# A change to a kernel

A Trainium2 kernel in raw Bass. Each change is traced through the code before it is run; then its result is given, and at the end why.

## The inputs

From the reference program:

~~~python
kernel_name = 'mk_early_fusion_embed_d1_tok_img768_r4_48d7e0'
~~~

The reference program's inputs, by name, type and shape:

~~~text
x: float32 [64, 3, 224, 224]
x_txt: int32 [64, 128]
L0_tok_conv_w: float32 [192, 3, 16, 16]
L0_tok_conv_b: float32 [192]
L0_tok_pos_table: float32 [1024, 192]
L0_txt_emb: float32 [50257, 192]
L0_attn_W_in: float32 [192, 768]
L0_attn_W_x: float32 [384, 80]
L0_attn_W_dt: float32 [48, 384]
L0_attn_b_dt: float32 [384]
L0_attn_A_log: float32 [384, 16]
L0_attn_D_skip: float32 [384]
L0_attn_W_out: float32 [384, 192]
L0_attn_gamma: float32 [192]
L0_attn_beta: float32 [192]
L0_ffn_w_fc: float32 [768, 192]
L0_ffn_b_fc: float32 [768]
L0_ffn_w_proj: float32 [192, 768]
L0_ffn_b_proj: float32 [192]
L0_ffn_alpha_e: float32 [3]
L0_ffn_alpha_r: float32 [3]
~~~

## The kernel

This version passes the check below. Parts that the changes do not touch are left out, as marked.

~~~python
from contextlib import ExitStack
import concourse.bass as bass
from concourse import mybir
F32 = mybir.dt.float32
BF16 = mybir.dt.bfloat16
I32 = mybir.dt.int32
ALU = mybir.AluOpType
ACT = mybir.ActivationFunctionType
AX = mybir.AxisListType
P = 128
BANK = 512
PATCH = 16
EPS = 1e-5
EMBED_CHOICES = (96, 144, 192)
RATIO_CHOICES = (2, 3, 4)
NO_ROW = 1 << 20
AHEAD = {"P": 2, "T": 2, "M": 6, "X": 2, "D": 3}
BEHIND = {"O": 2, "U": 2, "F": 6, "G": 2}
ORDER = (["P0", "P1", "T0", "T1", "O0", "O1"] + [f"M{m}" for m in range(6)] + ["X0", "X1", "U0", "U1"]
         + ["D0", "D1", "D2"] + [f"F{m}" for m in range(6)] + ["G0", "G1"])
WORK = 3
PAIRS = 16
UNITS = 12
RING = 4
class Batch:
    def __init__(self, o, it=None):
        self.o, self.it, self.par = o, it, o % 2
    def plus(self, k):
        return Batch(self.o + k, self.it)
    def index(self):
        return self.o if self.it is None else self.it * 2 + self.o
    def count(self, per, n):
        c = per * self.o + n
        if self.it is None:
            return max(c, 0)
        assert c >= 0
        return self.it * (2 * per) + c
    def pair_count(self, per):
        c = per * (self.o // 2)
        if self.it is None:
            return max(c, 0)
        assert c >= 0
        return self.it * per + c
def rows_of_slot(s, j):
    quad, halves = ((j // 3 + 1, (1, 2)), (j // 3 + 1, (3,)), (j // 3 + 2, (0,)))[j % 3]
    if quad < UNITS // 3:
        return [(s.batch, 4 * quad + i) for i in halves] if s.scan else []
    return [(s.batch.plus(1), 4 * (quad - UNITS // 3) + i) for i in halves] if s.ahead else []
class Step:
    def __init__(self, batch, first, ahead=True, scan=True, behind=True):
        self.batch, self.ahead, self.scan, self.behind = batch, ahead, scan, behind
        kinds = (AHEAD if ahead else {}) | (BEHIND if behind else {})
        self.items = {x: first + i for i, x in enumerate(x for x in ORDER if x[0] in kinds)}
        self.first, self.end = first, first + len(self.items)
    def work(self, item, it="own"):
        n = self.items[item] if isinstance(item, str) else self.first - item
        it = self.batch.it if isinstance(it, str) else it
        uses = n // WORK
        return n % WORK, uses if it is None else it * (2 * len(ORDER) // WORK) + uses
def wait(eng, sem, value):
    if not (isinstance(value, int) and value <= 0):
        eng.wait_ge(sem, value)
def build(nc, img_d, txt_d, convw_d, convb_d, pos_d, posid_d, emb_d, win_d, wx_d, wdt_d, bdt_d, alog_d, dskip_d,
          wout_d, gamma_d, beta_d, wfcT_d, bfc_d, wprojT_d, bproj_d, ae_d, ar_d, out_d):
    NB, _, KT, NPATCH = img_d.shape
    NTXT = txt_d.shape[1]
    NTOK, C = out_d.shape[1:]
    DI, NS = alog_d.shape
    R = wdt_d.shape[0]
    H = wfcT_d.shape[1]
    V = emb_d.shape[0]
    TP = NPATCH // 2
    TOK = [(0, TP), (TP, TP), (NPATCH, NTXT)]
    KD = DI // P
    KH = H // P
    CH = C // 2
    NQ = 4
    QS = NS // NQ
    IMGW = KT * NPATCH + P - TP + (NPATCH - 2 * TP)
    assert NTXT == P and KD == 3 and NQ * KD == UNITS and NQ * 4 == PAIRS and 2 * CH == C and NB % 2 == 0
    with ExitStack() as ctx:
        def sb(name, shape, dt=F32):
            return ctx.enter_context(nc.sbuf_tensor(name, shape, dt))
        def sem(name):
            return ctx.enter_context(nc.semaphore(name))
        y_ps = ctx.enter_context(nc.psum_tensor("y_ps", [P, KD, BANK], F32))
        row_ps = ctx.enter_context(nc.psum_tensor("row_ps", [P, 2, BANK], F32))
        work = [ctx.enter_context(nc.psum_tensor(f"work{i}", [P, BANK], F32)) for i in range(WORK)]
        ident = sb("ident", [P, P])
# ... lines 90 to 92 left out
        w_in = sb("w_in", [CH, 2, 2 * DI])
        w_dt_rows = sb("w_dt_rows", [P, KD, R])
        w_bc = sb("w_bc", [P, KD, 3, 2 * NS])
        w_dt = sb("w_dt", [R, DI])
        b_dt = sb("b_dt", [P, KD])
        d_skip = sb("d_skip", [P, KD])
        A = sb("A", [P, KD, NS])
        d_diag = sb("d_diag", [P, KD, P])
        w_out = sb("w_out", [P, KD, C])
        gamma = sb("gamma", [P, C])
# ... lines 103 to 114 left out
        h_post = sb("h_post", [P, 3, C])
        x_post = sb("x_post", [P, 3, C])
        res = sb("res", [P, 3, C])
# ... lines 118 to 123 left out
        mv = sb("mv", [P, 3, 3, 2])
        veps = sb("veps", [P, 3, 3])
        rstd = sb("rstd", [P, 3, 3])
        xT = sb("xT", [CH, 2, NTOK])
        x2T = sb("x2T", [CH, 2, NTOK])
        th = sb("th", [P, 2 * KD, NTOK])
        xz = sb("xz", [P, 2, 2 * KD, NTOK])
        dt_rows = sb("dt_rows", [R, NTOK])
# ... lines 132 to 140 left out
        w_bc3 = w_bc[:, :, :, :].rearrange("p k a n -> p k (a n)")
# ... lines 142 to 154 left out
        posted = sem("posted")
        stat_done = [sem(f"stat_done{i}") for i in range(3)]
        mv_done = [sem(f"mv_done{i}") for i in range(3)]
        veps_done = [sem(f"veps_done{i}") for i in range(3)]
        rstd_done = [sem(f"rstd_done{i}") for i in range(3)]
        xn_done = sem("xn_done")
        th_done = sem("th_done")
        bc_hi = sem("bc_hi")
        bc_left = sem("bc_left")
        bc_q = sem("bc_q")
        bc_lo = sem("bc_lo")
        abs_done = sem("abs_done")
        sp_act = sem("sp_act")
        sp_fix = sem("sp_fix")
        dt_done = sem("dt_done")
        u_done = sem("u_done")
        rows_mm = sem("rows_mm")
        rows_out = sem("rows_out")
        dA_done = sem("dA_done")
        dBx_done = sem("dBx_done")
        scan_done = sem("scan_done")
        prod_done = sem("prod_done")
        ysum_done = sem("ysum_done")
        y_read = sem("y_read")
        normed = sem("normed")
        scaled = sem("scaled")
        h2_done = sem("h2_done")
        xn2_done = sem("xn2_done")
        h2b_done = sem("h2b_done")
        weights_in = sem("weights_in")
        vectors_in = sem("vectors_in")
# ... lines 186 to 190 left out
        act_prep = sem("act_prep")
        pe_prep = sem("pe_prep")
        PRE = Step(Batch(-1), 0, scan=False, behind=False)
        FIRST = Step(Batch(0), PRE.end, behind=False)
        def odd(it):
            return Step(Batch(1, it), FIRST.end)
        def even(it):
            return Step(Batch(2, it), odd(it).end)
        LOOPS = NB // 2 - 1
        after = FIRST.end + LOOPS * 2 * len(ORDER)
        LAST = Step(Batch(NB - 1), after, ahead=False)
        POST = Step(Batch(NB), LAST.end, ahead=False, scan=False)
        assert FIRST.end % WORK == 0
        def run(eng, step):
            step(PRE)
            step(FIRST)
            with eng.Fori(0, LOOPS) as it:
                step(odd(it))
                step(even(it))
            step(LAST)
            step(POST)
        def wait_filled(eng, s, item):
            bank, uses = s.work(item)
            wait(eng, filled[bank], uses + 1)
            return work[bank]
        def wait_drained(eng, s, item):
            bank, uses = s.work(item)
            wait(eng, drained[bank], uses + 1)
        def wait_alone(eng, sem, value):
            if isinstance(value, int):
                wait(eng, sem, value)
            else:
                value = eng.to_reg(value)
                eng.wait_ge(dve_prep, ALL_DVE)
                eng.wait_ge(sem, value)
        def drains(s, item):
            return drained[s.work(item)[0]]
        E = 32
        NE = E * NTXT
# ... lines 230 to 238 left out
        wx_raw = th[:, 0, 0:KD * (R + 2 * NS)].rearrange("p (k n) -> p k n", k=KD)
# ... lines 240 to 247 left out
        G = Bq[:, :, :, :].rearrange("p a n t -> p (a n t)")[:, 0:3 * H].rearrange("p (i h) -> p i h", i=3)
# ... lines 249 to 251 left out
        def _(sp):
            sp.wait_ge(pool_prep, 1)
            for half in range(2):
                q = slice(64 * half, 64 * half + 64)
                sp.dma_start(txt[q, :], txt_d).then_inc(txt_loaded, 16)
                sp.dma_start(padded[q, 64 + 64 * half:64 + NTXT], txt_d[:, 0:NTXT - 64 * half]).then_inc(txt_loaded, 16)
            sp.wait_ge(dve_prep, 1)
            for b in range(2):
                sp.dma_start(img[:, b, 0:KT * NPATCH], img_d[b].rearrange("p k t -> p (k t)")).then_inc(img_in[b], 16)
            sp.dma_start(convw[:], convw_d).then_inc(weights_in, 16)
            sp.dma_start(w_in[:], win_d.rearrange("(k p) n -> p k n", k=2)).then_inc(weights_in, 16)
            sp.dma_start(wx_raw, wx_d.rearrange("(k p) n -> p k n", p=P)).then_inc(weights_in, 16)
            sp.dma_start(w_dt[:], wdt_d).then_inc(weights_in, 16)
            sp.dma_start(w_out[:], wout_d.rearrange("(k p) n -> p k n", p=P)).then_inc(weights_in, 16)
            sp.dma_start(w0[:], wfcT_d.rearrange("(k p) n -> p k n", k=2)).then_inc(weights_in, 16)
            sp.dma_start(w1[:], wprojT_d.rearrange("(k p) n -> p k n", p=P)).then_inc(weights_in, 16)
            sp.dma_start(A[:], alog_d.rearrange("(k p) n -> p k n", p=P)).then_inc(weights_in, 16)
            sp.wait_ge(dve_prep, TOPS)
            sp.dma_start(best[0:64, 1, :], best[64:128, 0, :]).then_inc(top_in, 16)
            def load(c, s, it):
                bank, uses = s.work("P1", it)
                wait(sp, filled[bank], uses + 1)
                sp.dma_start(img[:, c.par, 0:KT * NPATCH], img_d[c.index()].rearrange("p k t -> p (k t)"))\
                  .then_inc(img_in[c.par], 16)
            def store(c, s, it):
                for g in range(2):
                    bank, uses = s.work(f"G{g}", it)
                    wait(sp, drained[bank], uses + 1)
                sp.dma_start(out_d[c.index(), 0:NPATCH, :].rearrange("(t p) c -> p t c", p=TP),
                             obuf[0:TP, c.par, 0:2, :]).then_inc(out_stored[c.par], 16)
                sp.dma_start(out_d[c.index(), NPATCH:NTOK, :], obuf[:, c.par, 2, :])\
                  .then_inc(out_stored[c.par], 16)
            load(Batch(2), PRE, None)
            load(Batch(3), FIRST, None)
            with sp.Fori(0, NB // 2 - 2) as it:
                for o in range(2):
                    s = (odd, even)[o](it)
                    store(Batch(o, it), s, it)
                    wait_alone(sp, out_stored[o], it * 32 + 32)
                    load(Batch(4 + o, it), s, it)
            for b in range(NB - 4, NB - 2):
                it = b // 2
                s = (odd, even)[b % 2](0)
                store(Batch(b), s, it)
            store(Batch(NB - 2), LAST, None)
            store(Batch(NB - 1), POST, None)
            for q in range(2):
                sp.wait_ge(out_stored[q], 32 * (NB // 2))
        @block.gpsimd
        def _(pool):
            prep = [0]
            def link(ins):
                ins.then_inc(pool_prep, 1)
                prep[0] += 1
                pool.wait_ge(pool_prep, prep[0])
# ... lines 307 to 339 left out
            def norm(b, which):
                wait_alone(pool, mv_done[which], b.count(3, 3))
                nc.gpsimd.tensor_scalar(veps[:, which, :], mv[:, which, :, 1], EPS, None, ALU.add)\
                    .then_inc(veps_done[which], 1)
                pool.wait_ge(veps_done[which], b.count(1, 1))
                nc.gpsimd.tensor_tensor(rstd[:, which, :], veps[:, which, :], minus_half[:], ALU.pow)\
                    .then_inc(rstd_done[which], 1)
            def step(s):
                a, c = s.batch.plus(1), s.batch.plus(-1)
                for j in range(UNITS):
                    if j == 0 and s.ahead:
                        wait_alone(pool, txt_copied, a.count(1, 0))
                        nc.gpsimd.tensor_copy(txt_row[:], row_table[:, bass.ds(a.index(), 1)]).then_inc(row_ready, 1)
                        nc.gpsimd.memset(txt_tok[:], NO_ROW).then_inc(row_ready, 1)
                        nc.gpsimd.memset(txt_emb[:], 0.0).then_inc(row_ready, 1)
                        wait_alone(pool, row_ready, a.count(3, 3))
                        pool.indirect_dma_start(txt_tok[:], None, txt_d.rearrange("b (t o) -> (b t) o", o=1),
                                                bass.IndirectOffsetOnAxis(ap=txt_row[:, 0:1], axis=0),
                                                bounds_check=NB * NTXT - 1, oob_is_err=False).then_inc(tok_in, 16)
                    if j == 0 and s.behind:
                        wait_drained(pool, s, 2)
                        wait_drained(pool, s, 1)
                        wait(pool, xn_done, c.count(3, 3))
                        nc.gpsimd.tensor_tensor(h_post[:], h[:, c.par], beta[:, None, :].broadcast_to([P, 3, C]),
                                                ALU.add).then_inc(posted, 1)
                        nc.gpsimd.tensor_copy(x_post[:], xn[:, c.par]).then_inc(posted, 1)
                    if j == 0 and s.ahead:
                        wait_alone(pool, tok_in, a.count(16, 16))
                        pool.indirect_dma_start(txt_emb[:], None, emb_d,
                                                bass.IndirectOffsetOnAxis(ap=txt_tok[:, 0:1], axis=0),
                                                bounds_check=V - 1, oob_is_err=False).then_inc(emb_in, 16)
                        pool.wait_ge(emb_in, a.count(16, 16))
                        wait_alone(pool, posted, a.plus(-2).count(2, 2))
                        nc.gpsimd.tensor_copy(h[:, a.par, 2, :], txt_emb[:]).then_inc(txt_copied, 1)
                    if j == 1 and s.ahead:
                        norm(a, 0)
                    if j == 3 and s.behind:
                        norm(c, 1)
                        norm(c, 2)
                        pool.wait_ge(h2_done, c.count(1, 1))
                        nc.gpsimd.tensor_tensor(h_post[:], res[:], b1[:, None, :].broadcast_to([P, 3, C]),
                                                ALU.add).then_inc(h2b_done, 1)
                    if j == 6 and s.ahead:
                        if s.behind:
                            wait_alone(pool, h2b_done, c.count(1, 1))
                        wait_alone(pool, bc_left, a.count(1, 1))
                        nc.gpsimd.tensor_copy(bc3[32:64, a.par], bc_rest[32:64, :]).then_inc(bc_lo, 1)
                        nc.gpsimd.tensor_copy(bc_mid[64:96, :], bc_rest[64:96, :]).then_inc(bc_q, 1)
                        pool.wait_ge(bc_q, a.count(1, 1))
                        nc.gpsimd.tensor_tensor(bc3[64:96, a.par], bc_rest[64:96, :], bc_mid[64:96, :],
                                                ALU.subtract).then_inc(bc_lo, 1)
                        pool.wait_ge(bc_lo, a.count(2, 2))
            run(pool, step)
        @block.scalar
        def _(act):
            act.wait_ge(weights_in, WEIGHTS)
            act.wait_ge(vectors_in, VECTORS)
            nc.scalar.activation(A[:], A[:], ACT.Exp).then_inc(act_prep, 1)
            act.wait_ge(act_prep, 1)
            nc.scalar.activation(A[:], A[:], ACT.Copy, scale=-1.0).then_inc(act_prep, 1)
            nc.scalar.activation(w_dt_rows[:], wx_raw[:, :, 0:R], ACT.Copy, scale=0.5).then_inc(act_prep, 1)
            for part in range(3):
                nc.scalar.activation(w_bc[:, :, part, :], wx_raw[:, :, R:R + 2 * NS], ACT.Copy, scale=0.5)\
                    .then_inc(act_prep, 1)
            nc.scalar.activation(w_out[:], w_out[:], ACT.Copy, scale=0.5).then_inc(act_prep, 1)
            act.wait_ge(act_prep, 7)
            act.wait_ge(dve_prep, ALL_DVE)
            nc.scalar.preload_act_table_set("exp_and_others")
            def decay(b, j):
                q, k, r = j // KD, j % KD, j % RING
                if j == 0:
                    act.wait_ge(dt_done, b.count(1, 1))
                wait(act, scan_done, b.count(UNITS, j + 1 - RING))
                for i in range(QS):
                    n = q * QS + i
                    last = nc.scalar.activation(dA[:, r, i, 1:NTOK], dt[:, b.par, k, 1:NTOK], ACT.Exp,
                                                scale=A[:, k, n:n + 1])
                last.then_inc(dA_done, 1)
            def rows(b, pair):
                q, kind, half = pair // 4, pair % 4 // 2, pair % 2
                act.wait_ge(rows_mm, b.count(PAIRS, pair + 1))
                wait(act, (dBx_done, prod_done)[kind], b.count(UNITS, KD * (q - 1)))
                dst = (Bq, Cq)[kind]
                nc.scalar.activation(dst[:, q % 2, 2 * half:2 * half + 2, :], row_ps[:, :, 0:NTOK], ACT.Copy)\
                    .then_inc(rows_out, 1)
            def step(s):
                a, c = s.batch.plus(1), s.batch.plus(-1)
                def tanh(names):
                    for m in names:
                        bank = wait_filled(act, s, f"M{m}")
                        nc.scalar.activation(th[:, m, :], bank[:, 0:NTOK], ACT.Tanh, scale=0.5).then_inc(th_done, 1)
                def gelu(names):
                    for m in names:
                        bank = wait_filled(act, s, f"F{m}")
                        nc.scalar.activation(gT[:, m, :], bank[:, 0:NTOK], ACT.Gelu_apprx_tanh, bias=b0[:, m:m + 1])\
                            .then_inc(drains(s, f"F{m}"), 1)
                def decay_of(n):
                    if n < UNITS:
                        if s.scan:
                            decay(s.batch, n)
                    elif s.ahead:
                        decay(a, n - UNITS)
                for j in range(UNITS):
# ... lines 443 to 458 left out
                    if j == 8:
                        if s.behind:
                            gelu(range(KH // 2, KH))
                        if s.ahead:
                            nc.scalar.preload_act_table_set("natural_log")
                            act.wait_ge(sp_act, a.count(3, 2))
                            nc.scalar.activation(dt[:, a.par], th[:, KD:2 * KD], ACT.Ln).then_inc(sp_act, 1)
                        nc.scalar.preload_act_table_set("exp_and_others")
                    if 1 <= j <= 5:
                        decay_of(j + 2)
                    if j == 2 and s.ahead:
                        for k in range(2):
                            bank = wait_filled(act, s, f"T{k}")
                            nc.scalar.activation(xT[:, k, :], bank[0:CH, 0:NTOK], ACT.Copy)\
                                .then_inc(drains(s, f"T{k}"), 1)
                    if j == 3 and s.ahead:
                        wait(act, sp_fix, a.count(2, 0))
                        tanh(range(0, 3))
                    if j == 4 and s.ahead:
                        tanh(range(3, 6))
                    if j == 5 and s.ahead:
                        bank = wait_filled(act, s, "X0")
                        nc.scalar.activation(dt_rows[:], bank[0:R, 0:NTOK], ACT.Copy).then_inc(drains(s, "X0"), 1)
                        bank = wait_filled(act, s, "X1")
                        nc.scalar.activation(bc3[:, a.par], bank[0:96, 0:NTOK], ACT.Copy).then_inc(bc_hi, 1)
                        wait(act, bc_lo, a.count(2, 0))
                        nc.scalar.activation(bc_rest[:], bank[0:96, 0:NTOK], ACT.Copy).then_inc(drains(s, "X1"), 1)
                    if j == 6:
                        for b, pair in pairs[0:1]:
                            rows(b, pair)
                        if s.behind:
                            for k in range(2):
                                bank = wait_filled(act, s, f"U{k}")
                                nc.scalar.activation(x2T[:, k, :], bank[0:CH, 0:NTOK], ACT.Copy)\
                                    .then_inc(drains(s, f"U{k}"), 1)
                        decay_of(8)
                        for b, pair in pairs[1:2]:
                            rows(b, pair)
                    if j == 6 and s.ahead:
                        for k in range(KD):
                            bank = wait_filled(act, s, f"D{k}")
                            nc.scalar.activation(th[:, k, :], bank[:, 0:NTOK], ACT.Abs, bias=b_dt[:, k:k + 1])\
                                .then_inc(abs_done, 1)
                            nc.scalar.activation(relu[:, k, :], bank[:, 0:NTOK], ACT.Relu, bias=b_dt[:, k:k + 1])\
                                .then_inc(drains(s, f"D{k}"), 1)
                        act.wait_ge(abs_done, a.count(3, 3))
                        nc.scalar.activation(th[:, 0:KD], th[:, 0:KD], ACT.Exp, scale=-1.0).then_inc(sp_act, 1)
                        act.wait_ge(sp_act, a.count(3, 1))
                        wait_drained(act, s, f"M{2 * KD - 1}")
                        nc.scalar.activation(th[:, KD:2 * KD], th[:, 0:KD], ACT.Identity, bias=1.0)\
                            .then_inc(sp_act, 1)
            run(act, step)
        @block.tensor
        def _(pe):
            pe.wait_ge(dve_prep, G_READY)
            pe.wait_ge(pool_prep, POOL_CONST)
            for i in range(3):
                for m in range(KH):
                    last = nc.tensor.matmul(work[0][:, i * KH + m:i * KH + m + 1], G[0:1, i, m * P:(m + 1) * P],
                                            ones[0:1, :], start=True, stop=True)
            last.then_inc(pe_prep, 1)
            pe.wait_ge(dve_prep, ROWS_READY)
            nc.tensor.transpose(work[1][:, 0:64], rows_f[0:64, :], ident[0:64, 0:64]).then_inc(pe_prep, 1)
            pe.wait_ge(act_prep, 7)
            pe.wait_ge(dve_prep, ALL_DVE)
            def begin(s, item):
                bank, uses = s.work(item)
                wait(pe, drained[bank], uses)
                return work[bank], filled[bank]
            def ysum(b, j):
                q, k, r = j // KD, j % KD, j % RING
                pe.wait_ge(prod_done, b.count(UNITS, j + 1))
                if q == 0:
                    wait(pe, y_read, b.count(KD, k + 1 - KD))
                    nc.tensor.matmul(y_ps[:, k, 0:NTOK], d_diag[:, k, :], xz[:, b.par, k, :], start=True, stop=False)
                for i in range(QS):
                    last = nc.tensor.matmul(y_ps[:, k, 0:NTOK], ident[:], st[:, r, i, :],
                                            start=False, stop=(q == NQ - 1 and i == QS - 1))
                last.then_inc(ysum_done, 1)
            def rows(b, pair):
                q, kind, half = pair // 4, pair % 4 // 2, pair % 2
                if pair == 0:
                    pe.wait_ge(bc_hi, b.count(1, 1))
                    pe.wait_ge(bc_lo, b.count(2, 2))
                wait(pe, rows_out, b.count(PAIRS, pair))
                for i in range(2):
                    n = kind * NS + q * QS + 2 * half + i
                    last = nc.tensor.matmul(row_ps[:, i, 0:NTOK], row_sel[:, n, :], bc3[:, b.par, :],
                                            start=True, stop=True)
                last.then_inc(rows_mm, 1)
            def step(s):
                a, c = s.batch.plus(1), s.batch.plus(-1)
                def project(names, weights, x, width):
                    for m in names:
                        bank, full = begin(s, f"{width}{m}")
                        for k in range(2):
                            last = nc.tensor.matmul(bank[:, 0:NTOK], weights[:, k, m * P:(m + 1) * P], x[:, k, :],
                                                    start=(k == 0), stop=(k == 1))
                        last.then_inc(full, 1)
                def turn(item, x):
                    for k in range(2):
                        bank, full = begin(s, f"{item}{k}")
                        for t, (t0, n) in enumerate(TOK):
                            last = nc.tensor.transpose(bank[0:CH, t0:t0 + n], x[0:n, t, k * CH:(k + 1) * CH],
                                                       ident[0:n, 0:n])
                        last.then_inc(full, 1)
                def to_tokens(item, x, weights, n, banks=(0, 1)):
                    for g in banks:
                        tiles = ((0, 1), (2,))[g]
                        bank, full = begin(s, f"{item}{g}")
                        for i, t in enumerate(tiles):
                            t0 = TOK[t][0]
                            for k in range(n):
                                last = nc.tensor.matmul(bank[:, i * C:(i + 1) * C], x[:, k, t0:t0 + P],
                                                        weights[:, k, :], start=(k == 0), stop=(k == n - 1))
                        last.then_inc(full, 1)
                for j in range(UNITS):
                    if j == 0 and s.behind:
                        ysum(c, UNITS - 1)
                    if j == 0 and s.ahead:
                        pe.wait_ge(img_in[a.par], a.plus(2).pair_count(16))
                        for t in range(2):
                            bank, full = begin(s, f"P{t}")
                            for k in range(KT):
                                t0 = k * NPATCH + t * TP
                                last = nc.tensor.matmul(bank[:, 0:C], img[:, a.par, t0:t0 + P], convw[:, k, :],
                                                        start=(k == 0), stop=(k == KT - 1))
                            last.then_inc(full, 1)
                    if j == 6 and s.behind:
                        pe.wait_ge(xn2_done, c.count(3, 3))
                        turn("U", xn2)
                    if j == 10 and s.behind:
                        to_tokens("G", gT, w1, KH, (1,))
                    pairs = rows_of_slot(s, j)
                    if pairs:
                        rows(*pairs[0])
                    if s.scan and j >= 1:
                        ysum(s.batch, j - 1)
                    if len(pairs) > 1:
                        rows(*pairs[1])
                    if j == 2 and s.ahead:
                        pe.wait_ge(xn_done, a.count(3, 3))
                        turn("T", xn[:, a.par])
                    if j == 2 and s.behind:
                        pe.wait_ge(y_read, c.count(KD, KD))
                        to_tokens("O", yz, w_out, KD)
                    if j == 3 and s.ahead:
                        wait_drained(pe, s, "T1")
                        project(range(0, 3), w_in, xT, "M")
                    if j == 4 and s.ahead:
                        project(range(3, 6), w_in, xT, "M")
                    if j == 5 and s.ahead:
                        wait_drained(pe, s, "M2")
                        for item, rows_of, n in (("X0", w_dt_rows, R), ("X1", w_bc3, 96)):
                            bank, full = begin(s, item)
                            for k in range(KD):
                                last = nc.tensor.matmul(bank[0:n, 0:NTOK], rows_of[:, k, :], xz[:, a.par, k, :],
                                                        start=(k == 0), stop=(k == KD - 1))
                            last.then_inc(full, 1)
                    if j == 6 and s.ahead:
                        wait_drained(pe, s, "X0")
                        for k in range(KD):
                            bank, full = begin(s, f"D{k}")
                            nc.tensor.matmul(bank[:, 0:NTOK], w_dt[:, k * P:(k + 1) * P], dt_rows[:],
                                             start=True, stop=True).then_inc(full, 1)
                    if j == 7 and s.behind:
                        wait_drained(pe, s, "U1")
                        project(range(0, KH // 2), w0, x2T, "F")
                    if j == 8 and s.behind:
                        project(range(KH // 2, KH), w0, x2T, "F")
                    if j == 9 and s.behind:
                        wait_drained(pe, s, "F5")
                        to_tokens("G", gT, w1, KH, (0,))
            run(pe, step)
        @block.vector
        def _(dve):
            prep = [0]
            def link(ins):
                ins.then_inc(dve_prep, 1)
                prep[0] += 1
                dve.wait_ge(dve_prep, prep[0])
# ... lines 640 to 667 left out
            for i, e in enumerate(EMBED_CHOICES):
                link(nc.vector.tensor_tensor(w1[:, :, lo:e], w1[:, :, lo:e],
                                             g_cols[:, i, :, None].broadcast_to([P, KH, e - lo]), ALU.mult))
                link(nc.vector.tensor_scalar(b1[:, lo:e], b1[:, lo:e], c1[:, i:i + 1], None, ALU.mult))
                lo = e
            for k in range(KD):
                link(nc.vector.tensor_scalar(d_diag[:, k, :], ident[:], d_skip[:, k:k + 1], 0.5, ALU.mult, ALU.mult))
            dve.wait_ge(pos_in, 48)
            link(nc.vector.tensor_tensor(pos[:], pos[:], convb[:, None, :].broadcast_to([P, 2, C]), ALU.add))
            dve.wait_ge(txt_loaded, 64)
            for chunk in range(2):
                shifted = padded[:, chunk * E:chunk * E + NTXT]
                shifted = bass.AP(tensor=shifted.tensor, offset=shifted.offset,
# ... lines 681 to 707 left out
            def normalise(b, which, x, out, done):
                dve.wait_ge(rstd_done[which], b.count(1, 1))
                for t in range(3):
                    nc.vector.tensor_scalar(out[:, t, :], x[:, t, :], mv[:, which, t, 0:1],
                                            rstd[:, which, t:t + 1], ALU.subtract, ALU.mult).then_inc(done, 1)
            def moments(b, which, x, last=None):
                for t in range(3):
                    if t == 2 and last is not None:
                        dve.wait_ge(*last)
                    nc.vector.bn_stats(stats[:, which, t, :], x[:, t, :]).then_inc(stat_done[which], 1)
                wait_alone(dve, stat_done[which], b.count(3, 3))
                for t in range(3):
                    nc.vector.bn_aggr(mv[:, which, t, :], stats[:, which, t, :]).then_inc(mv_done[which], 1)
            def drive(b, j):
                q, k, r = j // KD, j % KD, j % RING
                if j == 0:
                    dve.wait_ge(u_done, b.count(1, 1))
                if k == 0:
                    dve.wait_ge(rows_out, b.count(PAIRS, 4 * q + 2))
                wait(dve, ysum_done, b.count(UNITS, j + 1 - RING))
                nc.vector.tensor_tensor(st[:, r], u[:, b.par, k, None, :].broadcast_to([P, QS, NTOK]), Bq[:, q % 2],
                                        ALU.mult).then_inc(dBx_done, 1)
            def scan(b, j):
                r = j % RING
                dve.wait_ge(dA_done, b.count(UNITS, j + 1))
                dve.wait_ge(dBx_done, b.count(UNITS, j + 1))
                nc.vector.tensor_tensor_scan(rings[:, 1, r, :], rings[:, 0, r, :], rings[:, 1, r, :], 0.0,
                                             ALU.mult, ALU.add).then_inc(scan_done, 1)
            def weigh(b, j):
                q, r = j // KD, j % RING
                if j % KD == 0:
                    dve.wait_ge(rows_out, b.count(PAIRS, 4 * q + 4))
                dve.wait_ge(scan_done, b.count(UNITS, j + 1))
                nc.vector.tensor_tensor(st[:, r], st[:, r], Cq[:, q % 2], ALU.mult).then_inc(prod_done, 1)
            def step(s):
                a, c = s.batch.plus(1), s.batch.plus(-1)
                def gate(names):
                    for m in names:
                        bank = wait_filled(dve, s, f"M{m}")
                        dve.wait_ge(th_done, a.count(6, m + 1))
                        nc.vector.scalar_tensor_tensor(xz[:, a.par, m, :], th[:, m, :], 1.0, bank[:, 0:NTOK],
                                                       ALU.add, ALU.mult).then_inc(drains(s, f"M{m}"), 1)
                def gated_sums():
                    for k in range(KD):
                        dve.wait_ge(ysum_done, c.count(UNITS, UNITS - KD + k + 1))
                        nc.vector.tensor_tensor(yz[:, k, :], y_ps[:, k, 0:NTOK], xz[:, c.par, KD + k, :], ALU.mult)\
                            .then_inc(y_read, 1)
                def embed():
                    wait(dve, posted, a.plus(-2).count(2, 2))
                    for t in range(2):
                        bank = wait_filled(dve, s, f"P{t}")
                        nc.vector.tensor_tensor(h[:, a.par, t, :], bank[:, 0:C], pos[:, t, :], ALU.add)\
                            .then_inc(drains(s, f"P{t}"), 1)
                    wait_drained(dve, s, "P0")
                    wait_drained(dve, s, "P1")
                    moments(a, 0, h[:, a.par], (txt_copied, a.count(1, 1)))
                def sum_tokens(item, x, out):
                    for g, (t0, t1) in enumerate(((0, 2), (2, 3))):
                        bank = wait_filled(dve, s, f"{item}{g}")
                        nc.vector.tensor_tensor(out[:, t0:t1, :],
                                                bank[:, 0:(t1 - t0) * C].rearrange("p (t c) -> p t c", c=C),
                                                x[:, t0:t1, :], ALU.add).then_inc(drains(s, f"{item}{g}"), 1)
                def mixed():
                    dve.wait_ge(posted, c.count(2, 2))
                    sum_tokens("O", x_post, res)
                    wait_drained(dve, s, "O0")
                    wait_drained(dve, s, "O1")
                    moments(c, 1, res)
                def second():
                    normalise(c, 1, res, res, normed)
                    dve.wait_ge(normed, c.count(3, 3))
                    nc.vector.tensor_tensor(res[:], res[:], gamma[:, None, :].broadcast_to([P, 3, C]), ALU.mult)\
                        .then_inc(scaled, 1)
                    dve.wait_ge(scaled, c.count(1, 1))
                    nc.vector.tensor_tensor(res[:], res[:], h_post[:], ALU.add).then_inc(h2_done, 1)
                    dve.wait_ge(h2_done, c.count(1, 1))
                    moments(c, 2, res)
                def rest_of_rows():
                    dve.wait_ge(bc_hi, a.count(1, 1))
                    wait_drained(dve, s, "X1")
                    nc.vector.tensor_tensor(bc_rest[:], bc_rest[:], bc3[:, a.par], ALU.subtract)\
                        .then_inc(bc_left, 1)
                def rounding():
                    dve.wait_ge(sp_act, a.count(3, 2))
                    nc.vector.scalar_tensor_tensor(corr[:], th[:, KD:2 * KD], 1.0, th[:, 0:KD], ALU.subtract,
                                                   ALU.subtract).then_inc(sp_fix, 1)
                    dve.wait_ge(sp_fix, a.count(2, 1))
                    nc.vector.tensor_tensor(corr[:], relu[:], corr[:], ALU.subtract).then_inc(sp_fix, 1)
                def steps_of_time():
                    dve.wait_ge(sp_act, a.count(3, 3))
                    dve.wait_ge(sp_fix, a.count(2, 2))
                    nc.vector.tensor_tensor(dt[:, a.par], dt[:, a.par], corr[:], ALU.add).then_inc(dt_done, 1)
                    dve.wait_ge(dt_done, a.count(1, 1))
                    nc.vector.scalar_tensor_tensor(u[:, a.par], xz[:, a.par, 0:KD], 0.5, dt[:, a.par], ALU.mult,
                                                   ALU.mult).then_inc(u_done, 1)
                def output():
                    if c.it is None:
                        wait(dve, out_stored[c.par], c.pair_count(32))
                    dve.wait_ge(h2b_done, c.count(1, 1))
                    sum_tokens("G", h_post, obuf[:, c.par])
                for j in range(UNITS):
                    if j == 5 and s.ahead:
                        gate(range(3, 6))
                    if s.scan:
                        scan(s.batch, j)
                    if j == 1 and s.behind:
                        gated_sums()
                    if j == 2 and s.ahead:
                        dve.wait_ge(mv_done[0], a.count(3, 3))
                        normalise(a, 0, h[:, a.par], xn[:, a.par], xn_done)
                    if j == 3 and s.behind:
                        mixed()
                    if j == 4 and s.ahead:
                        gate(range(0, 3))
                    if j == 4 and s.behind:
                        second()
                    if j == 5 and s.behind:
                        normalise(c, 2, res, xn2, xn2_done)
                    if s.scan and j + 1 < UNITS:
                        drive(s.batch, j + 1)
                    if s.ahead and j + 1 == UNITS:
                        drive(a, 0)
                    if j == 1 and s.ahead:
                        embed()
                    if j == 7 and s.ahead:
                        rest_of_rows()
                    if j == 8 and s.ahead:
                        rounding()
                    if s.scan:
                        weigh(s.batch, j)
                    if j == 9 and s.ahead:
# ... lines 839 to 842 left out
WEIGHTS = 16 * 8
VECTORS = 16 * (6 + 3)
POOL_CONST = 15
G_READY = 1 + 3 + 1 + 9
CHUNK0 = G_READY + 5 + 1 + 2 + 1 + 1 + 2 + 6 + 3 + 1 + 4
TOPS = CHUNK0 + 4 + 1
ROWS_READY = TOPS + 6
ALL_DVE = ROWS_READY + 2
def kernel(x, x_txt, L0_tok_conv_w, L0_tok_conv_b, L0_tok_pos_table, L0_txt_emb, L0_attn_W_in, L0_attn_W_x,
# ... lines 852 to 856 left out
    NB, CI, HW, _ = x.shape
    C = L0_tok_conv_w.shape[0]
    NT = x_txt.shape[1]
# ... lines 860 to 879 left out
    args = [nc.dram_tensor(k, v.shape, mybir.dt.from_np(v.dtype), kind="ExternalInput").ap() for k, v in arrays.items()]
    out = nc.dram_tensor("out_dram", (NB, side * side + NT, C), F32, kind="ExternalOutput").ap()
# ... lines 882 to 885 left out
~~~

## The check

Each version is built for the chip and then run in the instruction-level simulator with its race detector on. The run must end, and the outputs must be finite and agree with the reference within bounds. A version can fail by a data race, a semaphore race, a deadlock, NaN or inf, wrong values, a read of memory that it has not written, or a refusal by the build. The simulator fills memory that was never written with NaN and refuses most reads of bytes that still belong to an earlier tile. The race detector takes semaphore waits and drains, with what follows from them, as order. Queue order serves between TensorE's matmuls and transposes, except in the row-tile case below; on another engine it does not order a compute instruction's write after an earlier compute instruction's read, whatever the distance. It also counts as data races, when nothing orders them, two engines on one PSUM bank and 32-partition quadrant, reads included; two matmuls from different row tiles of one tiling mode into one bank and quadrant; and two Pool instructions in which different Q7 cores both read or both write the same 16 partitions, the cores being counted from each operand's start partition. A wait on an engine's compute instruction covers its earlier compute instructions. Most reads of SBUF or PSUM bytes last written under another tensor's name are refused, padding included.

## Change 1, to the kernel above

~~~diff
--- before.py
+++ after.py
@@ -158,7 +158,6 @@
         veps_done = [sem(f"veps_done{i}") for i in range(3)]
         rstd_done = [sem(f"rstd_done{i}") for i in range(3)]
         xn_done = sem("xn_done")
-        th_done = sem("th_done")
         bc_hi = sem("bc_hi")
         bc_left = sem("bc_left")
         bc_q = sem("bc_q")
@@ -176,7 +175,6 @@
         prod_done = sem("prod_done")
         ysum_done = sem("ysum_done")
         y_read = sem("y_read")
-        normed = sem("normed")
         scaled = sem("scaled")
         h2_done = sem("h2_done")
         xn2_done = sem("xn2_done")
@@ -376,7 +374,7 @@
                     if j == 3 and s.behind:
                         norm(c, 1)
                         norm(c, 2)
-                        pool.wait_ge(h2_done, c.count(1, 1))
+                        pool.wait_ge(h2_done, c.count(3, 3))
                         nc.gpsimd.tensor_tensor(h_post[:], res[:], b1[:, None, :].broadcast_to([P, 3, C]),
                                                 ALU.add).then_inc(h2b_done, 1)
                     if j == 6 and s.ahead:
@@ -397,12 +395,11 @@
             nc.scalar.activation(A[:], A[:], ACT.Exp).then_inc(act_prep, 1)
             act.wait_ge(act_prep, 1)
             nc.scalar.activation(A[:], A[:], ACT.Copy, scale=-1.0).then_inc(act_prep, 1)
-            nc.scalar.activation(w_dt_rows[:], wx_raw[:, :, 0:R], ACT.Copy, scale=0.5).then_inc(act_prep, 1)
+            nc.scalar.activation(w_dt_rows[:], wx_raw[:, :, 0:R], ACT.Copy).then_inc(act_prep, 1)
             for part in range(3):
-                nc.scalar.activation(w_bc[:, :, part, :], wx_raw[:, :, R:R + 2 * NS], ACT.Copy, scale=0.5)\
+                nc.scalar.activation(w_bc[:, :, part, :], wx_raw[:, :, R:R + 2 * NS], ACT.Copy)\
                     .then_inc(act_prep, 1)
-            nc.scalar.activation(w_out[:], w_out[:], ACT.Copy, scale=0.5).then_inc(act_prep, 1)
-            act.wait_ge(act_prep, 7)
+            act.wait_ge(act_prep, 6)
             act.wait_ge(dve_prep, ALL_DVE)
             nc.scalar.preload_act_table_set("exp_and_others")
             def decay(b, j):
@@ -424,10 +421,11 @@
                     .then_inc(rows_out, 1)
             def step(s):
                 a, c = s.batch.plus(1), s.batch.plus(-1)
-                def tanh(names):
+                def silu(names):
                     for m in names:
                         bank = wait_filled(act, s, f"M{m}")
-                        nc.scalar.activation(th[:, m, :], bank[:, 0:NTOK], ACT.Tanh, scale=0.5).then_inc(th_done, 1)
+                        nc.scalar.activation(xz[:, a.par, m, :], bank[:, 0:NTOK], ACT.Silu)\
+                            .then_inc(drains(s, f"M{m}"), 1)
                 def gelu(names):
                     for m in names:
                         bank = wait_filled(act, s, f"F{m}")
@@ -464,18 +462,23 @@
                             act.wait_ge(sp_act, a.count(3, 2))
                             nc.scalar.activation(dt[:, a.par], th[:, KD:2 * KD], ACT.Ln).then_inc(sp_act, 1)
                         nc.scalar.preload_act_table_set("exp_and_others")
-                    if 1 <= j <= 5:
+                    if 1 <= j <= 3 or j == 5:
                         decay_of(j + 2)
                     if j == 2 and s.ahead:
                         for k in range(2):
                             bank = wait_filled(act, s, f"T{k}")
                             nc.scalar.activation(xT[:, k, :], bank[0:CH, 0:NTOK], ACT.Copy)\
                                 .then_inc(drains(s, f"T{k}"), 1)
+                    if j == 3:
+                        decay_of(6)
                     if j == 3 and s.ahead:
-                        wait(act, sp_fix, a.count(2, 0))
-                        tanh(range(0, 3))
+                        nc.scalar.preload_act_table_set("silu_and_others")
+                        if s.behind:
+                            act.wait_ge(y_read, c.count(KD, KD))
+                        silu(range(0, 3))
                     if j == 4 and s.ahead:
-                        tanh(range(3, 6))
+                        silu(range(3, 6))
+                        nc.scalar.preload_act_table_set("exp_and_others")
                     if j == 5 and s.ahead:
                         bank = wait_filled(act, s, "X0")
                         nc.scalar.activation(dt_rows[:], bank[0:R, 0:NTOK], ACT.Copy).then_inc(drains(s, "X0"), 1)
@@ -484,17 +487,16 @@
                         wait(act, bc_lo, a.count(2, 0))
                         nc.scalar.activation(bc_rest[:], bank[0:96, 0:NTOK], ACT.Copy).then_inc(drains(s, "X1"), 1)
                     if j == 6:
-                        for b, pair in pairs[0:1]:
-                            rows(b, pair)
                         if s.behind:
                             for k in range(2):
                                 bank = wait_filled(act, s, f"U{k}")
                                 nc.scalar.activation(x2T[:, k, :], bank[0:CH, 0:NTOK], ACT.Copy)\
                                     .then_inc(drains(s, f"U{k}"), 1)
                         decay_of(8)
-                        for b, pair in pairs[1:2]:
+                        for b, pair in pairs[0:1]:
                             rows(b, pair)
                     if j == 6 and s.ahead:
+                        wait(act, sp_fix, a.count(2, 0))
                         for k in range(KD):
                             bank = wait_filled(act, s, f"D{k}")
                             nc.scalar.activation(th[:, k, :], bank[:, 0:NTOK], ACT.Abs, bias=b_dt[:, k:k + 1])\
@@ -504,9 +506,11 @@
                         act.wait_ge(abs_done, a.count(3, 3))
                         nc.scalar.activation(th[:, 0:KD], th[:, 0:KD], ACT.Exp, scale=-1.0).then_inc(sp_act, 1)
                         act.wait_ge(sp_act, a.count(3, 1))
-                        wait_drained(act, s, f"M{2 * KD - 1}")
                         nc.scalar.activation(th[:, KD:2 * KD], th[:, 0:KD], ACT.Identity, bias=1.0)\
                             .then_inc(sp_act, 1)
+                    if j == 6:
+                        for b, pair in pairs[1:2]:
+                            rows(b, pair)
             run(act, step)
         @block.tensor
         def _(pe):
@@ -519,7 +523,7 @@
             last.then_inc(pe_prep, 1)
             pe.wait_ge(dve_prep, ROWS_READY)
             nc.tensor.transpose(work[1][:, 0:64], rows_f[0:64, :], ident[0:64, 0:64]).then_inc(pe_prep, 1)
-            pe.wait_ge(act_prep, 7)
+            pe.wait_ge(act_prep, 6)
             pe.wait_ge(dve_prep, ALL_DVE)
             def begin(s, item):
                 bank, uses = s.work(item)
@@ -584,9 +588,25 @@
                                 last = nc.tensor.matmul(bank[:, 0:C], img[:, a.par, t0:t0 + P], convw[:, k, :],
                                                         start=(k == 0), stop=(k == KT - 1))
                             last.then_inc(full, 1)
+                    if j == 4 and s.ahead:
+                        project(range(3, 6), w_in, xT, "M")
+                    if j == 5 and s.ahead:
+                        wait_drained(pe, s, "M2")
+                        for item, rows_of, n in (("X0", w_dt_rows, R), ("X1", w_bc3, 96)):
+                            bank, full = begin(s, item)
+                            for k in range(KD):
+                                last = nc.tensor.matmul(bank[0:n, 0:NTOK], rows_of[:, k, :], xz[:, a.par, k, :],
+                                                        start=(k == 0), stop=(k == KD - 1))
+                            last.then_inc(full, 1)
                     if j == 6 and s.behind:
                         pe.wait_ge(xn2_done, c.count(3, 3))
                         turn("U", xn2)
+                    if j == 6 and s.ahead:
+                        wait_drained(pe, s, "X0")
+                        for k in range(KD):
+                            bank, full = begin(s, f"D{k}")
+                            nc.tensor.matmul(bank[:, 0:NTOK], w_dt[:, k * P:(k + 1) * P], dt_rows[:],
+                                             start=True, stop=True).then_inc(full, 1)
                     if j == 10 and s.behind:
                         to_tokens("G", gT, w1, KH, (1,))
                     pairs = rows_of_slot(s, j)
@@ -605,22 +625,6 @@
                     if j == 3 and s.ahead:
                         wait_drained(pe, s, "T1")
                         project(range(0, 3), w_in, xT, "M")
-                    if j == 4 and s.ahead:
-                        project(range(3, 6), w_in, xT, "M")
-                    if j == 5 and s.ahead:
-                        wait_drained(pe, s, "M2")
-                        for item, rows_of, n in (("X0", w_dt_rows, R), ("X1", w_bc3, 96)):
-                            bank, full = begin(s, item)
-                            for k in range(KD):
-                                last = nc.tensor.matmul(bank[0:n, 0:NTOK], rows_of[:, k, :], xz[:, a.par, k, :],
-                                                        start=(k == 0), stop=(k == KD - 1))
-                            last.then_inc(full, 1)
-                    if j == 6 and s.ahead:
-                        wait_drained(pe, s, "X0")
-                        for k in range(KD):
-                            bank, full = begin(s, f"D{k}")
-                            nc.tensor.matmul(bank[:, 0:NTOK], w_dt[:, k * P:(k + 1) * P], dt_rows[:],
-                                             start=True, stop=True).then_inc(full, 1)
                     if j == 7 and s.behind:
                         wait_drained(pe, s, "U1")
                         project(range(0, KH // 2), w0, x2T, "F")
@@ -671,7 +675,7 @@
                 link(nc.vector.tensor_scalar(b1[:, lo:e], b1[:, lo:e], c1[:, i:i + 1], None, ALU.mult))
                 lo = e
             for k in range(KD):
-                link(nc.vector.tensor_scalar(d_diag[:, k, :], ident[:], d_skip[:, k:k + 1], 0.5, ALU.mult, ALU.mult))
+                link(nc.vector.tensor_scalar(d_diag[:, k, :], ident[:], d_skip[:, k:k + 1], None, ALU.mult))
             dve.wait_ge(pos_in, 48)
             link(nc.vector.tensor_tensor(pos[:], pos[:], convb[:, None, :].broadcast_to([P, 2, C]), ALU.add))
             dve.wait_ge(txt_loaded, 64)
@@ -741,12 +745,6 @@
                 nc.vector.tensor_tensor(st[:, r], st[:, r], Cq[:, q % 2], ALU.mult).then_inc(prod_done, 1)
             def step(s):
                 a, c = s.batch.plus(1), s.batch.plus(-1)
-                def gate(names):
-                    for m in names:
-                        bank = wait_filled(dve, s, f"M{m}")
-                        dve.wait_ge(th_done, a.count(6, m + 1))
-                        nc.vector.scalar_tensor_tensor(xz[:, a.par, m, :], th[:, m, :], 1.0, bank[:, 0:NTOK],
-                                                       ALU.add, ALU.mult).then_inc(drains(s, f"M{m}"), 1)
                 def gated_sums():
                     for k in range(KD):
                         dve.wait_ge(ysum_done, c.count(UNITS, UNITS - KD + k + 1))
@@ -774,13 +772,16 @@
                     wait_drained(dve, s, "O1")
                     moments(c, 1, res)
                 def second():
-                    normalise(c, 1, res, res, normed)
-                    dve.wait_ge(normed, c.count(3, 3))
-                    nc.vector.tensor_tensor(res[:], res[:], gamma[:, None, :].broadcast_to([P, 3, C]), ALU.mult)\
-                        .then_inc(scaled, 1)
-                    dve.wait_ge(scaled, c.count(1, 1))
-                    nc.vector.tensor_tensor(res[:], res[:], h_post[:], ALU.add).then_inc(h2_done, 1)
-                    dve.wait_ge(h2_done, c.count(1, 1))
+                    dve.wait_ge(mv_done[1], c.count(3, 3))
+                    for t in range(3):
+                        nc.vector.scalar_tensor_tensor(res[:, t, :], res[:, t, :], mv[:, 1, t, 0:1], gamma[:],
+                                                       ALU.subtract, ALU.mult).then_inc(scaled, 1)
+                    dve.wait_ge(rstd_done[1], c.count(1, 1))
+                    dve.wait_ge(scaled, c.count(3, 3))
+                    for t in range(3):
+                        nc.vector.scalar_tensor_tensor(res[:, t, :], res[:, t, :], rstd[:, 1, t:t + 1], h_post[:, t, :],
+                                                       ALU.mult, ALU.add).then_inc(h2_done, 1)
+                    dve.wait_ge(h2_done, c.count(3, 3))
                     moments(c, 2, res)
                 def rest_of_rows():
                     dve.wait_ge(bc_hi, a.count(1, 1))
@@ -798,16 +799,14 @@
                     dve.wait_ge(sp_fix, a.count(2, 2))
                     nc.vector.tensor_tensor(dt[:, a.par], dt[:, a.par], corr[:], ALU.add).then_inc(dt_done, 1)
                     dve.wait_ge(dt_done, a.count(1, 1))
-                    nc.vector.scalar_tensor_tensor(u[:, a.par], xz[:, a.par, 0:KD], 0.5, dt[:, a.par], ALU.mult,
-                                                   ALU.mult).then_inc(u_done, 1)
+                    nc.vector.tensor_tensor(u[:, a.par], xz[:, a.par, 0:KD], dt[:, a.par], ALU.mult)\
+                        .then_inc(u_done, 1)
                 def output():
                     if c.it is None:
                         wait(dve, out_stored[c.par], c.pair_count(32))
                     dve.wait_ge(h2b_done, c.count(1, 1))
                     sum_tokens("G", h_post, obuf[:, c.par])
                 for j in range(UNITS):
-                    if j == 5 and s.ahead:
-                        gate(range(3, 6))
                     if s.scan:
                         scan(s.batch, j)
                     if j == 1 and s.behind:
@@ -817,8 +816,6 @@
                         normalise(a, 0, h[:, a.par], xn[:, a.par], xn_done)
                     if j == 3 and s.behind:
                         mixed()
-                    if j == 4 and s.ahead:
-                        gate(range(0, 3))
                     if j == 4 and s.behind:
                         second()
                     if j == 5 and s.behind:
@@ -829,7 +826,7 @@
                         drive(a, 0)
                     if j == 1 and s.ahead:
                         embed()
-                    if j == 7 and s.ahead:
+                    if j == 6 and s.ahead:
                         rest_of_rows()
                     if j == 8 and s.ahead:
                         rounding()
~~~

### Trace

1. Hunks in order.
 - Semaphores `th_done` and `normed` go.
 - Pool's wait on `h2_done` becomes `c.count(3, 3)`.
 - ACT prep: scale 0.5 goes from `w_dt_rows` and `w_bc`, the `w_out` scaling goes, and `act_prep` is waited at 6.
 - `tanh` into `th` becomes `silu` into `xz[:, a.par, m, :]`, incrementing `drained`.
 - ACT order: `decay_of(6)` moves to slot 3; table loads and a `y_read` wait are added; the `sp_fix` wait moves to slot 6; at slot 6 `rows` for the first pair follows U and decay, and the second follows softplus; the M5 drain wait goes.
 - PE: `act_prep` 6; M3-5, X and D move ahead of the slot's `rows` and `ysum`.
 - DVE: `d_diag` loses 0.5; `gate` goes; `second` is rewritten with `scaled` and `h2_done` at 3 per batch; `u` becomes a `tensor_tensor`; `rest_of_rows` moves to slot 6.

2. Arithmetic. The old value was (tanh(z/2)+1)·z = 2·silu(z), offset by 0.5 in `w_dt_rows`, `w_bc`, `d_diag`, `u` and `w_out`. The new value is silu(z), and all five halves are gone. `d_diag` keeps one `link`, so `ALL_DVE` stands. The values agree.

3. `act_prep`. Exp 1, Copy 1, `w_dt_rows` 1, `w_bc` 3: total 6. ACT and PE both wait for 6. Does PE still see `w_out`? ACT began with `act.wait_ge(weights_in, WEIGHTS)`, and PE waits on later ACT instructions, so the DMA is ordered. No printed wait on 7 is left.

4. Can Silu overwrite `xz[:, a.par]` while batch a-2 = c is still being read? Readers of c: X matmuls and `d_diag` matmuls on PE, `u` and `gated_sums` on DVE. ACT has `act.wait_ge(y_read, c.count(KD, KD))`. For `odd(it)`, c = Batch(0, it), so the value is 6·it + 3, meaning all three gated sums. Each of those waited on `ysum_done` up to 12 for c, which follows every PE reader of c; `u` is earlier on DVE. PRE and FIRST write parity 0 and 1 for the first time, so skipping the wait there is sound. Closed by the `y_read` line.

5. New readers of ACT-written `xz`. PE's X has `wait_drained(pe, s, "M2")`: M2's drain is ACT's third Silu and covers M0 and M1. DVE's `u` follows `dve.wait_ge(sp_act, a.count(3, 3))`, whose Ln is after all six Silus on ACT. The z half, read by `gated_sums` two steps later, has the same cover.

6. `th`, `relu` and `corr`. Old readers of `th[:, 0:KD]`: `rounding`'s first operation, and Exp and Identity on ACT. Before Abs stands `wait(act, sp_fix, a.count(2, 0))`, i.e. both rounding operations of the previous batch, which also frees `relu`. Does Identity overwrite `th[:, KD:2 * KD]` while the previous Ln reads it on the same engine? Queue order does not serve, but `act.wait_ge(sp_act, a.count(3, 1))` needs 3a+1 increments, Ln's included. For a = 0 the only earlier tenant printed is `wx_raw`, whose copies are ordered by `act_prep` 6.

7. `work` banks in a full step from bank 0: P0 0, P1 1, T0 2, T1 0, O0 1, O1 2, M0 0, M1 1, M2 2, M3 0, M4 1, M5 2, X0 0, X1 1, U0 2, U1 0, D0 1, D1 2, D2 0. ACT now drains M instead of DVE. Can two increments of `drained` be unordered? Each use is filled only after `begin` waits for the previous drain, and each drainer waits `filled`, so the increments form a chain. No bank is read by one engine while another holds it.

8. Deadlock, slots 3 and 4. ACT 3: rows 9 and 10 (the ACT lines that issue them are partly left out), decay 5 and 6. Decay 6 needs `scan_done` 3, from DVE slot 2. Then `y_read`, from DVE slot 1. M1 and M2 need O0 and O1 drained by DVE's `mixed` in slot 3; `scan(3)` there uses decay 3 from ACT slot 1. PE 4: M3-5 wait on Silus 0-2, which need only the M fills from PE 3. Then rows 11 and `ysum(3)`. ACT 4 drains rows 11, then M3-5. No cycle.

9. Slots 5 and 6. PE 5: X0 and X1 wait on M3 and M4 drains (ACT 4), then rows 12. ACT rows 12 needs `dBx_done` 6, from `drive(5)` in DVE slot 4. PE 6: U0 needs M5, U1 needs X0; D1 needs U0 and D2 needs U1. Is rows 13, now issued after D on PE, wanted by ACT before it drains U? ACT drains U0 and U1, does decay 8, then `rows(b, pair)` for `pairs[0:1]`, so D1 and D2 can start and rows 13 follows. PE then does `ysum(5)` and rows 14; ACT does D, Exp, Identity, then rows 14, whose `prod_done` need is 6. The old first-place order would have cycled here; the moved line closes it.

10. `rest_of_rows` in DVE slot 6 blocks `weigh(6)` until X1 is drained by ACT 5. ACT 5 needs rows 12, decay 7 (`scan_done` 4) and X: nothing past DVE slot 4. DVE's `drive(7)` needs `ysum_done` 4, i.e. PE 4. Closed. In PRE and FIRST the items are fewer: M5, X0, X1 precede D0, D1, D2 in banks 0, 1, 2, all drained before D.

11. `second`. (x − mean)·gamma, then ·rstd + h_post: the same value. Operands are [P, C] SBUF tensors with [P, 1] scalars, legal for VectorE. The first op waits `mv_done[1]` at 3, which follows the `bn_stats` reads of `res`; the second waits `scaled` at 3 and `rstd_done[1]`. Three increments per batch match `c.count(3, 3)` on DVE and Pool. Pool's `h_post` write and next `rstd` write follow `h2_done` 3, so DVE's reads are covered. `veps` read `mv` before `rstd_done`, which DVE still awaits before its next `bn_aggr`.

12. Tables. The Trainium skill says that a function missing from the active set gives wrong results without a fault, and that copy is in every set. Between the `silu_and_others` and `exp_and_others` loads the printed ACT work is Silu; decay 6 was moved before the load, and rows use Copy. Silu is listed among the functions; the skill does not say that a set of this exact name exists.

13. Weighing. No printed line yields a fault. The riskiest new access is Silu's write of `xz[:, a.par]` over batch c, closed by the `y_read` wait; next is the slot 6 reordering, closed by U being drained before rows 13. What remains is the set name and the left-out ACT lines. The forecast is a pass.

Verdict before the run: it passes the check (chance of passing: 85 in 100).

### Result

The version passed the check.

## Why change 1 passed

A near version deadlocked:

~~~text
DeadlockException: Deadlock detected!
simulate(): machine quiescent with 9 timeline(s) still parked — deadlock:
  Core 0: PE waits for ACT, ACT waits for PE.
  The program has branches, so an instruction said to be still to come may never run.
  Core 0: PE is stuck at I-1794 (Matmult, kernel.py:607): drained2 (Sem105) is 14 and must be >= 15. ACT I-734 (Activation, kernel.py:470) adds 1 on each pass of its loop, and ACT is stuck in that loop at I-818; 25 more instructions would add to it.
[cut]
~~~

From that version to this one:

~~~diff
--- before.py
+++ after.py
@@ -488,6 +488,4 @@
                         nc.scalar.activation(bc_rest[:], bank[0:96, 0:NTOK], ACT.Copy).then_inc(drains(s, "X1"), 1)
                     if j == 6:
-                        for b, pair in pairs[0:1]:
-                            rows(b, pair)
                         if s.behind:
                             for k in range(2):
@@ -496,5 +494,5 @@
                                     .then_inc(drains(s, f"U{k}"), 1)
                         decay_of(8)
-                        for b, pair in pairs[1:2]:
+                        for b, pair in pairs[0:1]:
                             rows(b, pair)
                     if j == 6 and s.ahead:
@@ -511,4 +509,7 @@
                         nc.scalar.activation(th[:, KD:2 * KD], th[:, 0:KD], ACT.Identity, bias=1.0)\
                             .then_inc(sp_act, 1)
+                    if j == 6:
+                        for b, pair in pairs[1:2]:
+                            rows(b, pair)
             run(act, step)
         @block.tensor
~~~

The change moves PE's `D` matmuls ahead of the slot's `rows` and `ysum`, so ACT's slot 6 order becomes binding. In a full step D1 shares `work` bank 2 with U0. `begin` therefore holds D1 until ACT's `x2T` copy has drained U0. PE issues `rows` 13 (`pairs[0]`) only after D2.

In the near version ACT ran `rows` for `pairs[0:1]` before draining U. ACT then likely waited in `rows` for `rows_mm`, PE waited for U0's drain, and neither could move.

The numbers fit. `FIRST.end` is 15 + 15 = 30, so in the first `odd` pass D1, item 17, has 10 + 5 = 15 earlier uses of its bank, and U0, item 14, is the use whose drain makes 15. The message says "drained2 (Sem105) is 14 and must be >= 15". It names PE and ACT as waiting on each other, though not the line of I-818.

This version drains U0 and U1 first and then runs `rows` 13, so every D matmul can start. The later place of `pairs[1:2]` is not needed to break this cycle: D0, D1 and D2 wait on X1, U0 and U1, not on `rows` 14.

The rule comes from the code: an engine's stream stops at a wait, and a bank is refilled only after its drain.

The other risk, Silu overwriting `xz` of batch c, is closed by `act.wait_ge(y_read, c.count(KD, KD))`.

On a chip. No chip run of this version is shown, and a pass in the simulator leaves that open.

The trace in hindsight. The forecast was right. Step 9 decided it: it found that D1 needs U0 and D2 needs U1, that PE now issues `rows` 13 after D, and that "The old first-place order would have cycled here". The near run confirms that. The pass settles step 12's doubt as far as the build and simulator go: the name `silu_and_others` was accepted and the values agreed. Step 8 placed ACT's `rows` 9 to 11 on left-out lines and noted this for 9 and 10; the pass is consistent with that placement.

To carry over. When matmuls that reuse a PSUM bank are moved ahead of other work on PE, check that the draining engine releases that bank before it waits for the work now issued later.
